# A change to a kernel

A Trainium2 kernel in raw Bass. Each change is traced through the code before it is run; then its result is given, and at the end why.

## The kernel

This version passes the check below. Parts that the changes do not touch are left out, as marked.

~~~python
from contextlib import ExitStack
import concourse.bass as bass
from concourse import mybir
F32 = mybir.dt.float32
BF16 = mybir.dt.bfloat16
I32 = mybir.dt.int32
ALU = mybir.AluOpType
ACT = mybir.ActivationFunctionType
AX = mybir.AxisListType.X
P = 128
D = 64
DE = 32
EJ = 4
EW = EJ * D
ER = 2 * EJ
EC = ER * D
EG = P * EJ
R = 16
RD = R * D
# ... lines 20 to 26 left out
MAGIC = float(0x5F3759DF)
NEWTON = 10
XS = 6
# ... lines 30 to 36 stand in the diff
        self.sem, self.incs = sem, incs
    def after(self, step, k=None):
        return step * self.incs + (self.incs if k is None else k)
    def part(self, eng, step, k):
        if step >= 0:
            eng.wait_ge(self.sem, step * self.incs + k)
# ... lines 43 to 54 stand in the diff
    def all_done(self, eng, steps):
        for s in range(max(0, steps - len(self.sems)), steps):
            self.done(eng, s)
def program(nc, t, out):
# ... lines 59 to 61 left out
    NS = N // STEP
# ... lines 63 to 66 left out
    S = NS + 1
    G = NG + 1
    PAIRS = NS // 2 + 1
    H1, H2 = 80, 96
    with ExitStack() as ctx:
        def sb(name, shape, dt=F32):
            return ctx.enter_context(nc.sbuf_tensor(name, shape, dt))
# ... lines 74 to 77 left out
        def stage(name, incs=1):
            return Stage(sem(name), incs)
        def slots(name, n, incs=16):
            return Slots([sem(f"{name}{q}") for q in range(n)], incs)
        agg_rows = nc.dram_tensor("agg_rows", (N, D), F32).ap()
# ... lines 83 to 89 stand in the diff
        fold = sb("fold", [P, D])
        ones = sb("ones", [P, P])
        twos = sb("twos", [P, P])
# ... lines 93 to 108 left out
        bn = sb("bn", [P, 2, D])
# ... lines 110 to 114 left out
        first = sb("first", [P, G * EJ])
        xt = [sb(f"xt{q}", [P, RD]) for q in range(XS)]
# ... lines 117 to 122 left out
        gout = [sb(f"gout{q}", [P, RD]) for q in range(2)]
        r_junk, zero = rb[0], rb[1]
        rsum = sb("rsum", [P, 2 * S])
        rsq = sb("rsq", [P, S])
        stat = sb("stat", [P, 5, 2 * R + 2 * ER])
        flat = gout[1]
# ... lines 129 to 135 left out
        agg = sb("agg", [P, G * EW])
        xe = [sb(f"xe{q}", [P, EC]) for q in range(4)]
        ec = [sb(f"ec{q}", [P, EC]) for q in range(4)]
        esq = [sb(f"esq{q}", [P, EC]) for q in range(2)]
        rr = [sb(f"rr{q}", [P, EC]) for q in range(6)]
        prod = sb("prod", [P, EW])
        score = [sb(f"score{q}", [P, EJ]) for q in range(2)]
        weighted = [sb(f"weighted{q}", [P, EJ, D + 1]) for q in range(2)]
        sums = [sb(f"sums{q}", [D + 1, EG]) for q in range(2)]
        heT = [sb(f"heT{q}", [P, EG]) for q in range(2)]
        inv = [sb(f"inv{q}", [P, EJ]) for q in range(2)]
        ragg = [sb(f"ragg{q}", [P, EW]) for q in range(2)]
# ... lines 148 to 159 stand in the diff
        x_ring = [sb(f"x_ring{q}", [P, EC]) for q in range(2)] + [gout[0][:, 0:EC], gout[0][:, EC:2 * EC]]
        agg_ring = [sb(f"agg_ring{q}", [P, EW]) for q in range(RS)]
        bncol = sb("bncol", [P, 2])
        bnz = sb("bnz", [P, 2, D])
        bne = sb("bne", [P, 2, D])
        bnw = heT[0][:, :].rearrange("p (i d) -> p i d", d=D)
# ... lines 166 to 177 left out
        s_b = sem("vector_bias_parts")
        s_put = sem("put_indices_ready")
        s_zero = sem("agg_rows_zeroed")
# ... lines 181 to 187 stand in the diff
        A_inv = stage("deviations_inverted", NEWTON + 1)
        A_h = stage("h_ready")
        A_t = stage("h_transposed", 2)
        A_ht = stage("hT_copied", 2)
        A_r = stage("r_product", 2)
        A_relu = stage("r_ready", 2)
        A_rsq = stage("r_squared")
# ... lines 195 to 201 stand in the diff
        E_ss = stage("edge_squares_summed")
        E_inv = stage("edge_deviations_inverted", NEWTON + 1)
        E_h = stage("edge_h_ready")
# ... lines 205 to 214 left out
        E_st = slots("edge_r_stored", 6)
        E_f = stage("agg_ready", 3)
        E_ra = stage("agg_times_r")
        E_asq = stage("agg_squared")
# ... lines 219 to 226 stand in the diff
        B_f = stage("x2_centered", 3)
        B_sq = stage("x2_squared")
        B_ss = stage("x2_squares_summed")
        B_inv = stage("x2_deviations_inverted", NEWTON + 1)
        B_h = stage("h2_ready")
        B_y = slots("h2_added_to_x2", CS)
        B_t = stage("h2_transposed", 2)
        B_ht = stage("h2T_copied", 2)
        B_c = stage("c_product", 2)
# ... lines 236 to 249 stand in the diff
        C_sq = stage("edge_x2_squared")
        C_ss = stage("edge_x2_squares_summed")
        C_inv = stage("edge_x2_deviations_inverted", NEWTON + 1)
# ... lines 253 to 266 left out
        C_put = slots("final_rows_scattered", 4, 16 * EJ)
# ... lines 268 to 272 left out
        def nodes_of(s):
            return P if s < NS else PT
        def edges_of(g):
            return P if g < NG else PT
# ... lines 277 to 280 left out
        def is_step(s):
            return 0 <= s < S
        def is_group(g):
            return 0 <= g < G
        def blocks(a, p):
            return a if p == P else a.rearrange("f (k n) -> f k n", n=P)[:, :, 0:p]
        def rows(a):
            return a.rearrange("p (r d) -> p r d", d=D)
        def side(a, k):
            return a.rearrange("p (j s d) -> p j s d", s=2, d=D)[:, :, k, :]
        def per_row(a, n=D):
            return a.unsqueeze(2).broadcast_to([a.shape[0], a.shape[1], n])
        def cols(a, w):
            return a.unsqueeze(1).broadcast_to([a.shape[0], w, a.shape[1]])
        def agg_of(g, p):
            return agg[0:p, g * EW:(g + 1) * EW]
# ... lines 297 to 300 left out
        def _(sp):
            def load_x(s):
                A_ctr.done(sp, s - XS)
                p = nodes_of(s)
                sp.dma_start(xt[s % XS][0:p, :], dense_rows(x, s)).then_inc(A_x.of(s), 16)
# ... lines 306 to 317 left out
            def store_r(s):
# ... lines 319 to 323 left out
                sp.dma_start(o, i).then_inc(A_st.of(s), 16)
# ... lines 325 to 329 left out
            def stash_x(n0, n1):
                for n in range(n0, n1):
                    g = group_of(n)
                    p = edges_of(g)
                    sp.wait_ge(G_x.of(n), G_x.after(n))
                    sp.dma_start(edge_x[g][0:p, :], x_ring[n % RS][0:p, :]).then_inc(X_st.of(n), 16)
            stashed = 0
            for i in range(PAIRS):
                a = 2 * i
                for s in (a + XS, a + XS + 1):
                    if is_step(s):
                        load_x(s)
                for s in (a - 2, a - 1):
                    if is_step(s):
# ... lines 344 to 346 left out
                due = i + 1
                stash_x(stashed, due)
                stashed = due
            def load_edge_x(n):
                E_ctr.done(sp, n - 4)
                sp.wait_ge(X_st.of(n), X_st.after(n))
                g = group_of(n)
                p = edges_of(g)
                sp.dma_start(xe[n % 4][0:p, :], edge_x[g][0:p, :]).then_inc(E_x.of(n), 16)
            def load_same(to, a, g, k, p0, p1, loaded):
                c = edges_of(g) * EJ
                sp.dma_start(to[p0:p1, 0:c], a[g * EG:g * EG + c].unsqueeze(0).broadcast_to([p1 - p0, c]))\
                  .then_inc(loaded.of(k), 16)
# ... lines 360 to 362 left out
            def store_edge_r(n):
# ... lines 364 to 366 left out
                sp.dma_start(edge_r[g][0:p, :], rr[n % 6][0:p, :]).then_inc(E_st.of(n), 16)
            def zero_rows(s):
                p = nodes_of(s)
# ... lines 370 to 373 left out
            store_r(S - 1)
            for i in range(PAIRS + 1):
                a = 2 * i
                due = min(G, max(PAIRS + 4 * (i + 1) // 3, a + 6))
                stash_x(stashed, due)
                stashed = due
                for n in (a, a + 1):
# ... lines 381 to 384 left out
                    for z in (2 * n, 2 * n + 1):
                        if is_step(z):
# ... lines 387 to 389 left out
            def load_rows(s):
                if s < XS:
                    sp.wait_ge(A_ctr.sem, A_ctr.after(S - 1))
                B_st.done(sp, s - XS)
                p = nodes_of(s)
                sp.dma_start(xt[s % XS][0:p, :], dense_rows(x, s)).then_inc(B_x.of(s), 16)
            def load_r(s):
                if s < 2:
                    sp.wait_ge(A_rsq.sem, A_rsq.after(S - 1))
                    A_st.all_done(sp, S)
                B_rb.done(sp, s - 2)
# ... lines 401 to 419 stand in the diff
                q = (g % 4) * DE
                sp.dma_start(attr[q:q + DE, 0:c], eaT[:, g * EG:g * EG + c]).then_inc(C_ea.of(g), 16)
            def load_prev(g):
                C_ms.done(sp, g - MS)
                if g < 2:
                    sp.wait_ge(E_scan.sem, E_scan.after(G - 1))
                elif g < MS:
                    sp.wait_ge(B_rt.sem, B_rt.after(S - 1))
# ... lines 428 to 439 stand in the diff
                load_r(s)
            for s in range(4, XS):
                load_rows(s)
            for i in range(PAIRS + 1):
                a = 2 * i
                for s in (a + 2, a + 3):
                    if is_step(s):
                        load_r(s)
# ... lines 448 to 473 stand in the diff
            B_st.all_done(sp, S)
            C_put.all_done(sp, G)
        @block.gpsimd
        def _(pool):
            A = nc.gpsimd
            A.memset(ident[:, :], 0.0).then_inc(s_c, 1)
            A.memset(ones[:, :], 1.0)
            A.memset(twos[:, :], 2.0)
            A.memset(ones16[:, :], 1.0)
            pool.wait_ge(s_c, 1)
            A.affine_select(out=ident[:, :], in_=ident[:, :], compare_op=ALU.not_equal, fill=1.0,
# ... lines 485 to 489 left out
            def gather(to, table, idx, signal):
                A.indirect_dma_start(to, None, table[:, :], bass.IndirectOffsetOnAxis(ap=idx, axis=0),
                                     bounds_check=limit, oob_is_err=False).then_inc(signal, 16)
            def scatter(table, idx, rows_of, signal):
                A.indirect_dma_start(table[:, :], bass.IndirectOffsetOnAxis(ap=idx, axis=0), rows_of, None,
                                     bounds_check=limit, oob_is_err=False).then_inc(signal, 16)
            def gather_x(n):
                g = group_of(n)
                p = edges_of(g)
                X_st.done(pool, n - RS)
                waits_end()
                for j in range(EJ):
                    for k, idx in enumerate((dst_idx, src_idx)):
                        c = (2 * j + k) * D
                        gather(x_ring[n % RS][0:p, c:c + D], x, idx_of(idx, g, j, p), G_x.of(n))
            def put_agg(n):
# ... lines 506 to 510 left out
                for j in range(EJ):
                    scatter(agg_rows, idx_of(put_first, g, j, p), agg_of(g, p)[:, j * D:(j + 1) * D], G_p.of(n))
            def gather_agg(g):
                p = edges_of(g)
                Y_st.done(pool, g - RS)
# ... lines 516 to 530 stand in the diff
                pool.wait_ge(C_fin.sem, C_fin.after(g))
                waits_end()
                for j in range(EJ):
                    scatter(out, idx_of(put_last, g, j, p), agg_of(g, p)[:, j * D:(j + 1) * D], C_put.of(g))
            for n in range(G):
                if n == 0:
                    pool.wait_ge(s_idx, 16)
                gather_x(n)
            pool.wait_ge(s_put, 2)
# ... lines 540 to 562 stand in the diff
            def inverse_sqrt(total, tmp, n_mean, eps, done):
                v, y, a = tmp
                done(V.tensor_scalar(v, total, n_mean, eps, ALU.mult, ALU.add))
                done(V.tensor_scalar(y.bitcast(I32), v.bitcast(I32), -0.5, MAGIC, ALU.mult, ALU.add))
                for _ in range(3):
                    done(V.scalar_tensor_tensor(out=a, in0=y, scalar=-0.5, in1=y, op0=ALU.mult, op1=ALU.mult))
                    done(V.tensor_tensor(a, a, v, ALU.mult))
                    done(V.scalar_tensor_tensor(out=y, in0=a, scalar=1.5, in1=y, op0=ALU.add, op1=ALU.mult))
            def in_stage(st, step):
                k = [0]
                def done(ins):
                    k[0] += 1
                    ins.then_inc(st.sem, 1)
                    st.part(dve, step, k[0])
# ... lines 577 to 580 left out
            def setup_weights():
# ... lines 582 to 590 left out
                for i in range(3):
                    for b in range(2):
                        V.tensor_copy(bias16[32 * i:32 * i + 1, b, :, :],
                                      cols(bias_part[32 * i:32 * i + 1, i, b, :], K)).then_inc(s_b, 1)
                dve.wait_ge(s_c, 2)
                V.tensor_tensor(fold[:, :], ident[:, 0:D], ident[:, D:P], ALU.add).then_inc(s_b, 1)
            def setup_same():
# ... lines 598 to 606 left out
                V.tensor_scalar(first[:, :], same_prev, -1.0, 1.0, ALU.mult, ALU.add).then_inc(s_v, 1)
                V.scalar_tensor_tensor(out=put_first[:, :], in0=same_prev, scalar=float(BEYOND), in1=dst_idx,
                                       op0=ALU.mult, op1=ALU.add).then_inc(s_put, 1)
                V.scalar_tensor_tensor(out=put_last[:, :], in0=same_next, scalar=float(BEYOND), in1=dst_idx,
                                       op0=ALU.mult, op1=ALU.add).then_inc(s_put, 1)
# ... lines 612 to 614 left out
            def sum_squares(total, squares, squared, step, st):
                squared.done(dve, step)
                V.tensor_reduce(total, rows(squares), AX, ALU.add).then_inc(st.sem, 1)
# ... lines 618 to 621 left out
            def subtract_mean(tile, source, total, st, step, k):
                V.tensor_reduce(total, rows(source), AX, ALU.add).then_inc(st.sem, 1)
                st.part(dve, step, k)
                V.scalar_tensor_tensor(out=rows(tile), in0=per_row(total), scalar=-1.0 / D, in1=rows(source),
                                       op0=ALU.mult, op1=ALU.add).then_inc(st.sem, 1)
            def relu_scale(tile, source, deviation, st):
                V.scalar_tensor_tensor(out=tile, in0=source, scalar=0.0, in1=per_row(deviation), op0=ALU.max,
                                       op1=ALU.mult).then_inc(st.sem, 1)
# ... lines 630 to 634 left out
            def center(s):
                p = nodes_of(s)
                dve.wait_ge(A_x.of(s), A_x.after(s))
# ... lines 638 to 656 left out
            def edge_center(n):
                p = edges_of(group_of(n))
                dve.wait_ge(E_x.of(n), E_x.after(n))
# ... lines 660 to 662 left out
            def edge_score(n):
# ... lines 664 to 668 left out
                V.tensor_tensor(rows(prod[0:p, :]), side(t_, 0), side(t_, 1), ALU.mult).then_inc(E_sc.sem, 1)
                dve.wait_ge(E_sc.sem, E_sc.after(n, 1))
                E_exp.done(dve, n - 2)
                V.tensor_reduce(score[n % 2][0:p, :], rows(prod[0:p, :]), AX, ALU.add).then_inc(E_sc.sem, 1)
# ... lines 673 to 678 left out
            def edge_scan(n):
                c = edges_of(group_of(n)) * EJ
                dve.wait_ge(E_wt.sem, E_wt.after(n))
                dve.wait_ge(E_sm.of(n), E_sm.after(n))
# ... lines 683 to 685 left out
                V.tensor_tensor_scan(sums[n % 2][:, 0:c][:, ::-1], same[n % 2][0:D + 1, 0:c][:, ::-1],
                                     bank(4 + n % 2)[0:D + 1, 0:c][:, ::-1], carry,
                                     ALU.mult, ALU.add).then_inc(E_scan.sem, 1)
            def edge_finish(n):
# ... lines 690 to 694 left out
                here = rows(agg_of(g, p))
                V.reciprocal(i_, acc[:, :, D]).then_inc(E_f.sem, 1)
                dve.wait_ge(E_f.sem, E_f.after(n, 1))
                V.tensor_tensor(i_, i_, first[0:p, g * EJ:(g + 1) * EJ], ALU.mult).then_inc(E_f.sem, 1)
                dve.wait_ge(E_f.sem, E_f.after(n, 2))
                V.tensor_tensor(here, acc[:, :, 0:D], per_row(i_), ALU.mult).then_inc(E_f.sem, 1)
# ... lines 701 to 708 left out
            for i in range(PAIRS + 2):
# ... lines 710 to 736 left out
            dve.wait_ge(A_relu.sem, A_relu.after(S - 1))
            dve.wait_ge(A_rsq.sem, A_rsq.after(S - 1))
            link(V.tensor_reduce(bncol[:, 0:1], rsum[:, :], AX, ALU.add))
            link(V.tensor_reduce(bncol[:, 1:2], rsq[:, :], AX, ALU.add))
            for k in range(2):
                link(V.tensor_scalar(bnz[:, k, :], fold[:, :], bncol[:, k:k + 1], None, ALU.mult))
            assert c[0] == BN_PARTS
            dve.wait_ge(E_stat.sem, E_stat.after(G - 1))
            link(V.tensor_reduce(bne[:, :, :], bank_sum.rearrange("p (k j d) -> p k d j", k=2, d=D), AX, ALU.add))
            dve.wait_ge(s_bnp, 1)
            mean, m2, var, v_, y_, a_, tmp = (bnw[:, i, :] for i in range(7))
            link(V.tensor_tensor(bne[:, :, :], bne[:, :, :], bank(4)[:, 0:P].rearrange("p (k d) -> p k d", d=D),
                                 ALU.add))
            link(V.tensor_scalar(bnw[:, 0:2, :], bne[:, :, :], 1.0 / N, None, ALU.mult))
            link(V.tensor_tensor(tmp, mean, mean, ALU.mult))
            link(V.tensor_tensor(var, m2, tmp, ALU.subtract))
            inverse_sqrt(var, (v_, y_, a_), 1.0, BN_EPS, link)
            link(V.tensor_tensor(bn[:, 0, :], bn_in[:, 0, :], y_, ALU.mult))
            link(V.tensor_tensor(tmp, mean, bn[:, 0, :], ALU.mult))
            link(V.tensor_tensor(bn[:, 1, :], bn_in[:, 1, :], tmp, ALU.subtract))
            for k in range(2):
                link(V.tensor_tensor(bnz[:, k, :], fold[:, :], bn[:, k, :], ALU.mult))
            link(V.tensor_reduce(bn2[:, :], bnz[:, :, :], AX, ALU.add))
            assert c[0] == BN_DONE
            def setup_fill():
# ... lines 762 to 766 left out
                V.tensor_tensor(fill_b[0:D, 0:D], ident[0:D, 0:D], bn[0:D, 0, :], ALU.mult).then_inc(s_fill, 1)
                for k in range(2):
                    V.tensor_copy(fill_b[D:D + 1, k * D:(k + 1) * D], bn[D:D + 1, 1, :]).then_inc(s_fill, 1)
            def x2_center(s):
                p = nodes_of(s)
                here = xt[s % XS][0:p, :]
                dve.wait_ge(B_x.of(s), B_x.after(s))
                dve.wait_ge(B_rt.sem, B_rt.after(s))
                V.tensor_tensor(here, W[0][0:p, :], here, ALU.add).then_inc(B_f.sem, 1)
                dve.wait_ge(B_f.sem, B_f.after(s, 1))
                B_t.done(dve, s - CS)
# ... lines 778 to 784 stand in the diff
                    x2_center(s)
# ... lines 786 to 791 stand in the diff
                    invert(i, nodes_of(pair[-1]), 0, R * len(pair), B_inv, B_ss, pair[-1])
                for s in pair:
# ... lines 794 to 808 stand in the diff
                dve.wait_ge(C_sm.of(g), C_sm.after(g))
                C_as.done(dve, g - 2)
                C_fs.done(dve, g - 1)
                carry = fillT[1 - g % 2][0:D, EG - 1:EG] if g else 0.0
                V.tensor_tensor_scan(fillT[g % 2][0:D, 0:c_], mask[g % MS][0:D, 0:c_], bank(0)[0:D, 0:c_], carry,
                                     ALU.mult, ALU.add).then_inc(C_fs.sem, 1)
            def edge_x2(g):
                p = edges_of(g)
                dve.wait_ge(C_as.sem, C_as.after(g))
# ... lines 818 to 820 left out
            def edge_h2(g):
                p = edges_of(g)
                t_ = ec[g % 4][0:p, :]
                relu_scale(rows(t_), rows(t_), estat(3, g, p), C_h)
                dve.wait_ge(C_h.sem, C_h.after(g, 1))
                dve.wait_ge(C_xd.sem, C_xd.after(g))
                here = rows(agg_of(g, p))
                V.tensor_tensor(here, here, side(t_, 0), ALU.add).then_inc(C_h.sem, 1)
            def message_scan(g):
                c_ = edges_of(g) * EJ
                dve.wait_ge(C_g2.sem, C_g2.after(g))
                dve.wait_ge(C_sm.of(g), C_sm.after(g))
# ... lines 833 to 835 left out
                V.tensor_tensor_scan(pairT[g % 4][D:P, 0:c_], mask[g % MS][D:P, 0:c_], m2T[g % 2][D:P, 0:c_], carry,
                                     ALU.mult, ALU.add).then_inc(C_ms.sem, 1)
            def edge_final(g):
                p = edges_of(g)
                here = rows(agg_of(g, p))
                dve.wait_ge(C_bt.sem, C_bt.after(g // 2))
# ... lines 842 to 849 stand in the diff
                pair = [g for g in (a, b) if is_group(g)]
                if is_group(a - 4):
                    message_scan(a - 4)
# ... lines 853 to 856 left out
                if is_group(b - 4):
                    message_scan(b - 4)
                if b in pair:
# ... lines 860 to 867 stand in the diff
                    sum_squares(estat(1, g, p), esq[g % 2][0:p, :], C_sq, g, C_ss)
                if pair:
# ... lines 870 to 877 stand in the diff
            A = nc.scalar
            act.wait_ge(s_w, 16)
            def square(s, ready, summed, st):
                p = nodes_of(s)
                ready.done(act, s)
                summed.done(act, s - 2)
                A.activation(sq[s % 2][0:p, :], xc[s % CS][0:p, :], ACT.Square).then_inc(st.sem, 1)
            def copy_hT(s, ready, taken, st):
                p = nodes_of(s)
                for b in range(2):
# ... lines 888 to 891 left out
                    A.activation(blocks(hT[:, c], p), blocks(src_bank[:, c], p), ACT.Copy).then_inc(st.sem, 1)
            def relu_r(s):
                p = nodes_of(s)
                A_st.done(act, s - 2)
                A_rsq.done(act, s - 2)
                for b in range(2):
                    c = slice(b * HALF, (b + 1) * HALF)
                    act.wait_ge(A_r.sem, A_r.after(s, b + 1))
                    A.activation(blocks(rT[s % 2][:, c], p), blocks(W[1][:, c], p), ACT.Relu, bias=bres2[:, :],
                                 accum_out=rsum[:, 2 * s + b:2 * s + b + 1]).then_inc(A_relu.sem, 1)
            def square_r(s):
                p = nodes_of(s)
                act.wait_ge(A_relu.sem, A_relu.after(s))
                A_rsq.done(act, s - 1)
                A.activation(blocks(r_junk[:, :], p), blocks(rT[s % 2][:, :], p), ACT.Square,
                             accum_out=rsq[:, s:s + 1]).then_inc(A_rsq.sem, 1)
            for i in range(PAIRS + 1):
                a, b = 2 * i, 2 * i + 1
                if is_step(a - 2):
                    copy_hT(a - 2, A_t, A_r, A_ht)
                if is_step(a):
                    square(a, A_ctr, A_ss, A_sq)
                if is_step(a - 2):
                    relu_r(a - 2)
                if is_step(b):
                    square(b, A_ctr, A_ss, A_sq)
                if is_step(a - 1):
                    copy_hT(a - 1, A_t, A_r, A_ht)
                if is_step(a - 2):
                    square_r(a - 2)
                if is_step(a - 1):
                    relu_r(a - 1)
                    square_r(a - 1)
            def edge_square(n, p, ready, summed, st):
                ready.done(act, n)
                summed.done(act, n - 2)
                A.activation(esq[n % 2][0:p, :], ec[n % 4][0:p, :], ACT.Square).then_inc(st.sem, 1)
            def edge_exp(n):
# ... lines 930 to 932 left out
                A.activation(weighted[n % 2][0:p, :, D], score[n % 2][0:p, :], ACT.Exp, bias=shift[0:p, :])\
                 .then_inc(E_exp.sem, 1)
            def copy_heT(n):
# ... lines 936 to 938 left out
                A.activation(blocks(heT[n % 2][:, :], p), blocks(bank(6), p), ACT.Copy).then_inc(E_tc.sem, 1)
            def relu_edges(n):
                p = edges_of(group_of(n))
                act.wait_ge(E_r.sem, E_r.after(n))
                E_st.done(act, n - 6)
                E_ra.done(act, n - 6)
                A.activation(rr[n % 6][0:p, :], bank(7)[0:p, :], ACT.Relu).then_inc(E_relu.sem, 1)
            def square_agg(n):
# ... lines 947 to 950 left out
                A.activation(aggsq[n % 2][0:p, :], agg_of(g, p), ACT.Square).then_inc(E_asq.sem, 1)
# ... lines 952 to 964 left out
            def norm_r(s):
                p = nodes_of(s)
                act.wait_ge(B_r.of(s), B_r.after(s))
                B_rt.done(act, s - 2)
                if s < 2:
                    act.wait_ge(A_rsq.sem, A_rsq.after(S - 1))
                    act.wait_ge(s_zero, 16 * S)
# ... lines 972 to 980 left out
            def gelu_out(s, b):
# ... lines 982 to 985 left out
                A.activation(gout[s % 2][0:p, c], bank(6 + b)[0:p, :], ACT.Gelu).then_inc(B_og.sem, 1)
            def copy_h2T(s, b):
# ... lines 988 to 991 left out
                A.activation(blocks(hT[:, c], p), blocks(W[1][:, c], p), ACT.Copy).then_inc(B_ht.sem, 1)
# ... lines 993 to 1024 left out
            def copy_edge(g):
# ... lines 1026 to 1029 left out
                if g == 0:
                    act.wait_ge(B_ss.sem, B_ss.after(S - 1))
                A.activation(pairT[g % 4][:, 0:c], bank(3)[:, 0:c], ACT.Copy).then_inc(C_tc.sem, 1)
            def copy_dst_x2(g):
                p = edges_of(g)
                act.wait_ge(C_f.sem, C_f.after(g))
                A.activation(rows(agg_of(g, p)), side(bank(1 + g % 2)[0:p, :], 0), ACT.Copy).then_inc(C_xd.sem, 1)
            def edge_gelu1(g):
# ... lines 1038 to 1040 left out
                A.activation(m1T[g % 2][0:H1, 0:c], bank(5)[0:H1, 0:c], ACT.Gelu, bias=bm1[:, :]).then_inc(C_g1.sem, 1)
# ... lines 1042 to 1047 left out
            def edge_gelu_c(g):
# ... lines 1049 to 1051 left out
                if g == 0:
                    act.wait_ge(B_rb.sem, B_rb.after(S - 1))
# ... lines 1054 to 1089 left out
        def _(pe):
            T = nc.tensor
# ... lines 1092 to 1124 left out
            def conv_product(n):
# ... lines 1126 to 1128 left out
                if n < 2:
                    pe.wait_ge(A_ht.sem, A_ht.after(S - 1))
# ... lines 1131 to 1141 left out
            def edge_r_product(n):
# ... lines 1143 to 1148 left out
                T.matmul(bank(7)[0:p, :], ones16[:, 0:p], b_res, start=False, stop=True).then_inc(E_r.sem, 1)
            def edge_stats(n):
# ... lines 1151 to 1154 left out
                if n == 0:
                    pe.wait_ge(A_relu.sem, A_relu.after(S - 1))
# ... lines 1157 to 1184 left out
            def transpose_r(s):
                p = nodes_of(s)
# ... lines 1187 to 1190 left out
                for k in range(K):
                    ins = T.transpose(W[0][0:p, k * P:(k + 1) * P], rb[s % 2][:, k * P:k * P + p], ident[:, :])
# ... lines 1193 to 1199 left out
            def c_product(s, b):
                p = nodes_of(s)
# ... lines 1202 to 1206 left out
                for i in range(2):
                    ins = T.matmul(blocks(bank(4 + i)[0:H2, :], p), wc1_node[i * D:i * D + D, :],
                                   blocks(hT[i * D:i * D + D, b * HALF:(b + 1) * HALF], p), start=True, stop=True)
                ins.then_inc(B_c.sem, 1)
            def out_product(s, b):
                p = nodes_of(s)
                to = bank(6 + b)
                pe.wait_ge(B_cg.sem, B_cg.after(s, b + 1))
                B_og.part(pe, s - 1, b + 1)
                for i in range(8):
                    T.matmul(to[0:p, i * D:i * D + D], cT[b][:, i % 2, (i // 2) * P:(i // 2) * P + p],
                             wc2[:, :], start=(i == 0), stop=False)
                T.matmul(to[0:p, :], ones16[:, 0:p], b_out, start=False, stop=True).then_inc(B_o.sem, 1)
            for i in range(PAIRS + 1):
                a, b = 2 * i, 2 * i + 1
                p, q = a - 2, a - 1
                if is_step(p):
# ... lines 1224 to 1226 left out
                if is_step(a):
                    transpose_r(a)
                if is_step(p):
                    c_product(p, 1)
                    out_product(p, 0)
                if is_step(q):
                    transpose_h2(q, 0)
                if is_step(b):
                    transpose_r(b)
                if is_step(p):
                    out_product(p, 1)
                if is_step(q):
# ... lines 1239 to 1243 left out
            def fill_transpose(g):
                p = edges_of(g)
                C_fs.done(pe, g - 1)
                if g == 0:
                    pe.wait_ge(B_f.sem, B_f.after(S - 1, 1))
                for j in range(EJ):
                    ins = T.transpose(bank(0)[0:D, j:p * EJ:EJ], agg_of(g, p)[:, j * D:(j + 1) * D], ident[0:p, 0:p])
                ins.then_inc(C_ft.sem, 1)
            def sum_edges(g):
                p = edges_of(g)
# ... lines 1254 to 1267 stand in the diff
                                   start=False, stop=(j == EJ - 1))
                ins.then_inc(C_as.sem, 1)
            def transpose_pair(g):
# ... lines 1271 to 1273 left out
                if g == 0:
                    pe.wait_ge(B_ht.sem, B_ht.after(S - 1))
                for j in range(EJ):
                    ins = T.transpose(bank(3)[:, j:p * EJ:EJ], ec[g % 4][0:p, j * P:(j + 1) * P], ident[0:p, 0:p])
                ins.then_inc(C_t.sem, 1)
            def message1(g):
                c = edges_of(g) * EJ
                k = (g % 4) * DE
                pe.wait_ge(C_ea.of(g), C_ea.after(g))
                C_g1.done(pe, g - 1)
                if g == 0:
                    pe.wait_ge(B_cg.sem, B_cg.after(S - 1))
                T.matmul(bank(5)[0:H1, 0:c], wm1_edge[k:k + DE, :], attr[k:k + DE, 0:c], start=True, stop=False)
                pe.wait_ge(C_tc.sem, C_tc.after(g))
                T.matmul(bank(5)[0:H1, 0:c], wm1[:, :], pairT[g % 4][:, 0:c], start=False, stop=True)\
                 .then_inc(C_m1.sem, 1)
            def message2(g):
# ... lines 1291 to 1293 left out
                T.matmul(bank(0)[D:P, 0:c], wm2[:, D:P], m1T[g % 2][0:H1, 0:c], start=True, stop=True)\
                 .then_inc(C_m2.sem, 1)
            def edge_c(g):
# ... lines 1297 to 1299 left out
                T.matmul(bank(4)[0:H2, 0:c], wc1[:, :], pairT[g % 4][:, 0:c], start=True, stop=True)\
                 .then_inc(C_c.sem, 1)
            def pair_out(k):
                C_og.done(pe, k - 1)
                if k == 0:
                    pe.wait_ge(B_og.sem, B_og.after(S - 1))
                for g in range(2 * k, min(2 * k + 2, G)):
# ... lines 1307 to 1309 left out
                    ins = T.matmul(bank(6)[h:h + D, 0:c], wc2[:, :], ecT[g % 2][0:H2, 0:c], start=True, stop=True)
                ins.then_inc(C_o.sem, 1)
            def pair_back(k):
# ... lines 1313 to 1316 left out
                if k == 0:
                    pe.wait_ge(B_og.sem, B_og.after(S - 1))
                for j in range(EJ):
                    ins = T.transpose(bank(7)[0:p, j * P:j * P + w], outT[k % 2][0:w, j:c:EJ], ident[0:w, 0:w])
# ... lines 1321 to 1326 left out
            for i in range(PAIRS + 3):
# ... lines 1328 to 1391 left out
def edge_layout(src, dst):
    import numpy as np
    E = len(src)
    G = -(-E // EG)
# ... lines 1396 to 1426 left out
~~~

## The check

Each version is built for the chip and then run in the instruction-level simulator with its race detector on. The run must end, and the outputs must be finite and agree with the reference within bounds. A version can fail by a data race, a semaphore race, a deadlock, NaN or inf, wrong values, a read of memory that it has not written, or a refusal by the build. The simulator fills memory that was never written with NaN and refuses most reads of bytes that still belong to an earlier tile.

## Change 1, to the kernel above

~~~diff
--- before.py
+++ after.py
@@ -30,7 +30,6 @@
 CS = 3
 RS = 4
 PUTS_AHEAD = 36
-FIN_LAG = 2
 MS = 8
 class Stage:
     def __init__(self, sem, incs=1):
@@ -43,12 +42,12 @@
     def done(self, eng, step):
         self.part(eng, step, self.incs)
 class Slots:
-    def __init__(self, sems, incs=16, first=0):
-        self.sems, self.incs, self.first = sems, incs, first
+    def __init__(self, sems, incs=16, before=0):
+        self.sems, self.incs, self.before = sems, incs, before
     def of(self, step):
-        return self.sems[(self.first + step) % len(self.sems)]
+        return self.sems[(self.before + step) % len(self.sems)]
     def after(self, step):
-        return ((self.first + step) // len(self.sems) + 1) * self.incs
+        return ((self.before + step) // len(self.sems) + 1) * self.incs
     def done(self, eng, step):
         if step >= 0:
             eng.wait_ge(self.of(step), self.after(step))
@@ -83,7 +82,6 @@
         r_rows = nc.dram_tensor("r_rows", (S, P, RD), F32).ap()
         edge_x = nc.dram_tensor("edge_x", (G, P, EC), F32).ap()
         edge_r = nc.dram_tensor("edge_r", (G, P, EC), F32).ap()
-        edge_agg = nc.dram_tensor("edge_agg", (G, P, EW), F32).ap()
         prev_row = nc.dram_tensor("prev_row", (E,), F32).ap()
         next_row = nc.dram_tensor("next_row", (E,), F32).ap()
         ident = sb("ident", [P, P])
@@ -148,12 +146,10 @@
         aggsq = [sb(f"aggsq{q}", [P, EW]) for q in range(2)]
         same = [sb(f"same{q}", [P, EG]) for q in range(2)]
         mask = [same[0], same[1]] + [t_[:, q * EG:(q + 1) * EG] for t_ in (rb[0], rb[1], xc[0]) for q in range(2)]
-        ga = [weighted[q][:, :, :].rearrange("p j d -> p (j d)")[:, 0:EW] for q in range(2)]
-        ga += [prod, sb("ga3", [P, EW])]
         fillT = sums
         fill_b = sb("fill_b", [D + 1, 2 * D])
         attr = sb("attr", [P, EG])
-        m1T, m2T = heT, rr[4:6]
+        m1T, m2T = heT, xe[0:2]
         ecT = [rT[0][:, q * EG:(q + 1) * EG] for q in range(2)]
         outT = [rT[1][:, q * EG:(q + 1) * EG] for q in range(2)]
         pairT = [sq[q // 2][:, (q % 2) * EG:(q % 2 + 1) * EG] for q in range(4)]
@@ -181,7 +177,7 @@
         s_bnd = sem("bn_vector")
         s_bnp = sem("bn_summed")
         s_fill = sem("fill_constants")
-        A_x = slots("x_loaded", XS)
+        A_x = slots("rows_loaded", XS)
         A_ctr = stage("centered", 2)
         A_sq = stage("squared")
         A_ss = stage("squares_summed")
@@ -195,7 +191,7 @@
         A_st = slots("r_stored", 2)
         G_x = slots("edge_x_gathered", RS, 16 * ER)
         X_st = slots("edge_x_stashed", RS)
-        E_x = slots("edge_x_loaded", 4)
+        E_x = slots("edge_rows_loaded", 6)
         E_sm = slots("same_next_loaded", 2)
         E_ctr = stage("edge_centered", 2)
         E_sq = stage("edge_squared")
@@ -219,8 +215,8 @@
         E_stat = stage("edge_stats_added")
         G_p = slots("agg_scattered", 4, 16 * EJ)
         G_a = slots("edge_agg_gathered", RS, 16 * EJ)
-        Y_st = slots("edge_agg_stashed", RS)
-        B_x = Slots(A_x.sems, first=S)
+        Y_st = slots("agg_added_to_edge_r", RS)
+        B_x = Slots(A_x.sems, before=S)
         B_r = slots("r_loaded", 2)
         B_rb = stage("r_normed")
         B_rt = stage("r_transposed")
@@ -236,14 +232,15 @@
         B_cg = stage("c_gelu", 2)
         B_o = stage("out_product", 2)
         B_og = stage("out_gelu", 2)
-        B_fin = slots("out_gelu_added", XS)
+        B_fin = stage("final_row_ready")
         B_st = slots("final_rows_stored", XS)
-        C_ld = slots("edge_rows_loaded", 4, 48)
+        C_ld = Slots(E_x.sems, before=G)
+        C_x = slots("edge_x_added", 4)
         C_ea = slots("edge_attr_loaded", 4)
         C_sm = slots("same_prev_loaded", MS)
         C_ft = stage("agg_transposed")
         C_fs = stage("agg_filled")
-        C_ra = stage("edge_r_scaled", 2)
+        C_ra = stage("edge_r_scaled")
         C_as = stage("edge_x2_summed")
         C_xd = stage("dst_x2_copied")
         C_f = stage("edge_x2_centered", 2)
@@ -401,19 +398,16 @@
                 p = nodes_of(s)
                 sp.dma_start(blocks(rT[s % 2][:, :], p), blocks(r_rows[s], p)).then_inc(B_r.of(s), 16)
             def store_final(s):
-                sp.wait_ge(B_fin.of(s), B_fin.after(s))
+                sp.wait_ge(B_fin.sem, B_fin.after(s))
                 p = nodes_of(s)
                 sp.dma_start(dense_rows(out, s), xt[s % XS][0:p, :]).then_inc(B_st.of(s), 16)
             def load_edges(g):
-                C_as.done(sp, g - 4)
+                C_as.done(sp, g - 6)
                 sp.wait_ge(Y_st.of(g), Y_st.after(g))
-                if g < 4:
-                    E_st.all_done(sp, G)
+                if g < 6:
                     sp.wait_ge(E_stat.sem, E_stat.after(G - 1))
                 p = edges_of(g)
-                sp.dma_start(xe[g % 4][0:p, :], edge_x[g][0:p, :]).then_inc(C_ld.of(g), 16)
-                sp.dma_start(rr[g % 4][0:p, :], edge_r[g][0:p, :]).then_inc(C_ld.of(g), 16)
-                sp.dma_start(ga[g % 4][0:p, :], edge_agg[g][0:p, :]).then_inc(C_ld.of(g), 16)
+                sp.dma_start(rr[g % 6][0:p, :], edge_r[g][0:p, :]).then_inc(C_ld.of(g), 16)
             def load_attr(g):
                 C_m1.done(sp, g - 4)
                 c = edges_of(g) * EJ
@@ -428,12 +422,6 @@
                     sp.wait_ge(B_t.sem, B_t.after(S - 1))
                     B_y.all_done(sp, S)
                 load_same(mask[g % MS], prev_row, g, g, 0, P, C_sm)
-            def stash_agg(g0, g1):
-                for g in range(g0, g1):
-                    p = edges_of(g)
-                    sp.wait_ge(G_a.of(g), G_a.after(g))
-                    sp.dma_start(edge_agg[g][0:p, :], agg_ring[g % RS][0:p, :]).then_inc(Y_st.of(g), 16)
-            stashed = 0
             for s in range(4):
                 load_rows(s)
             for s in range(2):
@@ -448,26 +436,21 @@
                 if i == PAIRS - 1:
                     for g in range(2):
                         load_prev(g)
-                    for g in range(4):
-                        load_attr(g)
+                    for g in range(6):
+                        if g < 4:
+                            load_attr(g)
                         load_edges(g)
                 for s in (a - 2, a - 1):
                     if is_step(s):
                         store_final(s)
                     if i > 0 and is_step(s + XS):
                         load_rows(s + XS)
-                due = min(G, max(stashed, a - 1 - G + PUTS_AHEAD))
-                stash_agg(stashed, due)
-                stashed = due
             for i in range(PAIRS + 1):
                 a = 2 * i
-                due = min(G, stashed + 3)
-                stash_agg(stashed, due)
-                stashed = due
                 if i == 0:
                     for g in range(2, 4):
                         load_prev(g)
-                for g, do in ((a + 4, load_prev), (a + 5, load_prev), (a + 4, load_edges), (a + 5, load_edges),
+                for g, do in ((a + 4, load_prev), (a + 5, load_prev), (a + 6, load_edges), (a + 7, load_edges),
                               (a + 4, load_attr), (a + 5, load_attr)):
                     if is_group(g):
                         do(g)
@@ -516,15 +499,19 @@
                 waits_end()
                 for j in range(EJ):
                     gather(agg_ring[g % RS][0:p, j * D:(j + 1) * D], agg_rows, idx_of(src_idx, g, j, p), G_a.of(g))
+            def add_agg(g):
+                p = edges_of(g)
+                pool.wait_ge(G_a.of(g), G_a.after(g))
+                A.dma_start(side(edge_r[g][0:p, :], 1), rows(agg_ring[g % RS][0:p, :]), accum_op=ALU.add)\
+                 .then_inc(Y_st.of(g), 16)
+            def add_x(g):
+                p = edges_of(g)
+                C_ra.done(pool, g)
+                A.dma_start(rr[g % 6][0:p, :], edge_x[g][0:p, :], accum_op=ALU.add).then_inc(C_x.of(g), 16)
             def add_h2(s):
                 p = nodes_of(s)
                 pool.wait_ge(B_h.sem, B_h.after(s))
                 A.dma_start(xt[s % XS][0:p, :], xc[s % CS][0:p, :], accum_op=ALU.add).then_inc(B_y.of(s), 16)
-            def add_out(s):
-                p = nodes_of(s)
-                pool.wait_ge(B_og.sem, B_og.after(s))
-                pool.wait_ge(B_y.of(s), B_y.after(s))
-                A.dma_start(xt[s % XS][0:p, :], gout[s % 2][0:p, :], accum_op=ALU.add).then_inc(B_fin.of(s), 16)
             def put_final(g):
                 p = edges_of(g)
                 C_put.done(pool, g - 4)
@@ -540,23 +527,36 @@
             pool.wait_ge(s_zero, 16 * S)
             for n in range(PUTS_AHEAD):
                 put_agg(n)
-            for s in range(S + FIN_LAG):
-                if is_step(s):
-                    add_h2(s)
-                if is_step(s - FIN_LAG):
-                    add_out(s - FIN_LAG)
+            for s in range(S):
+                add_h2(s)
                 n = PUTS_AHEAD + s
                 if is_group(n):
                     put_agg(n)
                 if n == G:
                     G_p.all_done(pool, G)
+                    E_st.all_done(pool, G)
                 if is_group(n - G):
                     gather_agg(n - G)
-            for g in range(S + FIN_LAG + PUTS_AHEAD - G, G):
-                gather_agg(g)
-            B_st.all_done(pool, S)
+                if is_group(n - G - 2):
+                    add_agg(n - G - 2)
+            ahead = S + PUTS_AHEAD - G
+            last = G - ahead + 1
+            put = 0
             for g in range(G):
-                put_final(g)
+                add_x(g)
+                if is_group(g + ahead):
+                    gather_agg(g + ahead)
+                if is_group(g + ahead - 2):
+                    add_agg(g + ahead - 2)
+                if g == last:
+                    B_st.all_done(pool, S)
+                due = min(g - 9, 2 * (g - last))
+                while put < due:
+                    put_final(put)
+                    put += 1
+            while put < G:
+                put_final(put)
+                put += 1
         @block.vector
         def _(dve):
             V = nc.vector
@@ -778,7 +778,13 @@
                 B_y.done(dve, s - CS)
                 B_sq.done(dve, s - 2)
                 subtract_mean(xc[s % CS][0:p, :], here, dstat(0, s, p), B_f, s, 2)
-            for i in range(PAIRS):
+            def final_rows(s):
+                p = nodes_of(s)
+                here = xt[s % XS][0:p, :]
+                dve.wait_ge(B_og.sem, B_og.after(s))
+                dve.wait_ge(B_y.of(s), B_y.after(s))
+                V.tensor_tensor(here, here, gout[s % 2][0:p, :], ALU.add).then_inc(B_fin.sem, 1)
+            for i in range(PAIRS + 1):
                 a, b = 2 * i, 2 * i + 1
                 pair = [s for s in (a, b) if is_step(s)]
                 for s in pair:
@@ -786,6 +792,8 @@
                 if a in pair:
                     p = nodes_of(a)
                     sum_squares(dstat(1, a, p), sq[0][0:p, :], B_sq, a, B_ss)
+                if is_step(a - 2):
+                    final_rows(a - 2)
                 if b in pair:
                     sum_squares(dstat(1, b, P), sq[1][:, :], B_sq, b, B_ss)
                 if pair:
@@ -794,15 +802,15 @@
                     p = nodes_of(s)
                     t_ = rows(xc[s % CS][0:p, :])
                     relu_scale(t_, t_, dstat(3, s, p), B_h)
+                if is_step(a - 1):
+                    final_rows(a - 1)
                 if i == 1:
                     setup_fill()
             def scale_r(g):
                 p = edges_of(g)
-                here = rows(rr[g % 4][0:p, :])
+                here = rows(rr[g % 6][0:p, :])
                 dve.wait_ge(C_ld.of(g), C_ld.after(g))
                 V.tensor_tensor(here, here, cols(bn[0:p, 0, :], ER), ALU.mult).then_inc(C_ra.sem, 1)
-                here = rows(ga[g % 4][0:p, :])
-                V.tensor_tensor(here, here, cols(bn[0:p, 0, :], EJ), ALU.mult).then_inc(C_ra.sem, 1)
             def fill_scan(g):
                 c_ = edges_of(g) * EJ
                 dve.wait_ge(C_ft.sem, C_ft.after(g))
@@ -842,8 +850,9 @@
                 dve.wait_ge(C_h.sem, C_h.after(g))
                 V.tensor_tensor(here, side(bank(7)[0:p, :], g % 2), here, ALU.add).then_inc(C_fin.sem, 1)
             dve.wait_ge(s_fill, 6)
+            for g in range(4):
+                scale_r(g)
             for g in range(2):
-                scale_r(g)
                 fill_scan(g)
             for i in range(PAIRS + 3):
                 a, b = 2 * i, 2 * i + 1
@@ -860,8 +869,9 @@
                     edge_x2(b)
                 if is_group(b - 6):
                     edge_final(b - 6)
+                if is_group(a + 4):
+                    scale_r(a + 4)
                 if is_group(a + 2):
-                    scale_r(a + 2)
                     fill_scan(a + 2)
                 for g in pair:
                     p = edges_of(g)
@@ -870,8 +880,9 @@
                     invert(i, P, 2 * R, 2 * R + ER * len(pair), C_inv, C_ss, pair[-1])
                 for g in pair:
                     edge_h2(g)
+                if is_group(b + 4):
+                    scale_r(b + 4)
                 if is_group(b + 2):
-                    scale_r(b + 2)
                     fill_scan(b + 2)
         @block.scalar
         def _(act):
@@ -1254,14 +1265,11 @@
                 to = bank(1 + g % 2)[0:p, :]
                 C_f.done(pe, g - 2)
                 C_xd.done(pe, g - 2)
-                pe.wait_ge(C_ld.of(g), C_ld.after(g))
                 if g == 0:
                     pe.wait_ge(B_ht.sem, B_ht.after(S - 1))
                     pe.wait_ge(s_fill, 6)
-                T.matmul(to, ident[0:p, 0:p], xe[g % 4][0:p, :], start=True, stop=False)
-                pe.wait_ge(C_ra.sem, C_ra.after(g))
-                T.matmul(side(to, 1), ident[0:p, 0:p], rows(ga[g % 4][0:p, :]), start=False, stop=False)
-                T.matmul(to, ident[0:p, 0:p], rr[g % 4][0:p, :], start=False, stop=False)
+                pe.wait_ge(C_x.of(g), C_x.after(g))
+                T.matmul(to, ident[0:p, 0:p], rr[g % 6][0:p, :], start=True, stop=False)
                 pe.wait_ge(C_fs.sem, C_fs.after(g))
                 for j in range(EJ):
                     ins = T.matmul(to[:, j * P:(j + 1) * P], fillT[g % 2][0:D + 1, j:p * EJ:EJ], fill_b[:, :],
~~~

### Trace

1. Hunks in order.
- `FIN_LAG` goes. `Slots.first` is renamed `before`. DRAM `edge_agg` goes.
- `ga` goes (it used `weighted`, `prod`, `ga3`). `m2T` moves from `rr[4:6]` to `xe[0:2]`.
- `E_x` gets 6 semaphores. `B_fin` becomes a `Stage`. `C_ld = Slots(E_x.sems, before=G)` with 16 per load. New `C_x` has 4 slots. `C_ra` has one increment.
- SP: `store_final` waits `B_fin.sem`. `load_edges` loads only `rr[g % 6]`, six ahead. `stash_agg` goes.
- Pool: new `add_agg` (SBUF to DRAM `edge_r`, accumulating) and `add_x` (DRAM to `rr`, accumulating). `add_out` goes, and `put_final` is interleaved.
- DVE: new `final_rows`, and `scale_r` runs four ahead on `rr` only.
- PE: `sum_edges` uses one matmul from `rr`, after `C_x`.

2. Sizes. N is not printed. `nodes_of` and `edges_of` share `PT`, and `dstat(1, b, P)` wants even NS. G = S = 49 fits, so PAIRS = 25, `ahead` = 36 and `last` = 14. These serve as trial numbers.

3. Arithmetic. Before, the bank got xe + bn·ga on side 1 + bn·rr. Now `edge_r` side 1 gets agg, `scale_r` forms bn·(r+agg), and `add_x` adds x. `gather_x` uses column `(2 * j + k) * D` with k = 1 for src, and `agg_ring` is gathered by `src_idx`, so `side(..., 1)` matches. The sum is the same up to rounding. `start=True` on the `rr` matmul covers the full [p, 512] bank, and the fill matmuls accumulate onto it.

4. Accumulating DMAs are legal only from GpSimd, as the Trainium skill's DMA page states. Both are issued from `nc.gpsimd`, all dtypes are F32, and neither destination names an element twice.

5. That page also warns that an accumulate loses any write landing between its read and write. For `edge_r[g]`, are the plain stores done? `E_st.all_done(pool, G)` sits at n == G (s = 13), and the first `add_agg(0)` is at s = 15. It closes. SP issues those stores before phase B, so this wait blocks nothing cyclically.

6. The removed `E_st.all_done(sp, G)` protected `rr` from overwrite under a store. Now `load_edges` waits `Y_st.of(g)`, whose DMA was issued after the pool's `E_st.all_done`. Other `rr` readers of phase A feed the statistics, and `E_stat.after(G - 1)` is still waited for g < 6.

7. Pool schedule. s = 48 gives n = 84: `gather_agg(35)`, `add_agg(33)`. Main g = 0: gather 36, add 34. g = 12: gather 48. g = 14: add 48. Nothing is missed. `gather_agg(g)` waits `Y_st` of g-4, and that add was issued two trips earlier. `G_a` of g is waited in `add_agg(g)` before gather g+4 increments the same semaphore. `Y_st` increments of g+4 start only after those of g are complete, so a late SP wait is met by the right ones.

8. `C_ld` shares `E_x.sems`: edge loads take steps 0..48 and C loads take 49 on. Step 49 uses semaphore 1 with threshold (49//6+1)·16 = 144. Semaphore 1 had steps 1, 7, ..., 43, which is 8 increments = 128. It agrees. `edge_center` waited all earlier ones before `E_stat` is complete. Load g+6 needs `C_as(g)`, which follows `C_x(g)`, `C_ra(g)` and the `C_ld(g)` wait.

9. Phase A now has 6 semaphores over 4 `xe` buffers. `E_ctr.done(sp, n - 4)` guards the buffers, and reuse at n+6 is later still.

10. `C_x` has 4 slots while `rr` has 6. Can `add_x(g+4)` increment while `add_x(g)` is in flight? Each posts +1 from 16 engines, so mixed counts would be a real fault. `add_x(g+4)` waits `C_ra(g+4)`. On DVE, `scale_r(a + 4)` stands after `edge_x2(b)`, which waits `C_as(b)`, and PE reaches that only after waiting `C_x(a)`. `scale_r(b + 4)` is later, after `C_x(b)`. Example: `scale_r(4)` follows `C_as(1)`. The first four have fresh semaphores. It closes.

11. `add_x` source `edge_x[g]`: the X_st stash was waited in `load_edge_x`, then `E_x` by DVE, then `C_ra` to the pool. `rr[g % 6]` is read by PE only after `C_x`, and reloaded only after `C_as.done(sp, g - 6)`.

12. `m2T` in `xe[0:2]`: each is [P, 512], equal to EG. C no longer loads `xe`, and the last readers were phase A centring on DVE, with phase B in between. `rr[4:6]` are now loaded at i = 24 of phase B. No printed alias uses them; lines 166-177 are left out.

13. `final_rows(s)` waits `B_og` and `B_y(s)`, then writes `xt`, and SP waits `B_fin`. `gout` reuse in `gelu_out` has its waits left out; a `B_fin.done(act, s - 2)` call would work on either class. `B_y` has 3 slots: at `final_rows(a-2)`, `add_h2(a+1)` has not been allowed, since `B_h(a+1)` comes later on DVE. At `final_rows(a-1)`, the sharer is a+2, later again.

14. Cycle through `final_rows(a-2)`? It needs out_product(a-2), thus h2(a-2), made one trip earlier. PE's `transpose_h2(q, 0)` and `transpose_r(b)` come before `out_product(p, 1)`. They need h2(a-1) from the previous trip and `B_f(a, 1)`, and DVE has done both centrings before it waits. `gelu_out(a-2)` may need `B_fin(a-4)`, done in trip i-1. No cycle is visible. Last trip i = 25 runs `final_rows(48)`.

15. SP at i = 24 issues `load_edges(0..5)` before its stores. `Y_st(5)` comes at s = 20, and `add_h2(20)` is long satisfied. In C, `load_edges(a + 6)` waits `C_as(a)`, and DVE needs that load in trip i+1.

16. `put_final`: at g = 14 `B_st.all_done` is waited with due = 0, and g = 15 puts 0 and 1. After `add_x(g)`, puts reach at most g-10. `edge_final(h)` runs in the trip with groups up to h+7, and PE may be a pair ahead at h+9. `add_x(h+10)` is already issued, so no cycle. The tail loop puts the rest.

17. Weighing. The riskiest new access is the four-slot `C_x` over accumulating DMAs, closed by `scale_r(a + 4)` following `edge_x2(b)`. Next is the accumulate on `edge_r`, closed by `E_st.all_done(pool, G)`. Unseen `gelu_out` waits and aliases leave some doubt. The forecast is that the version passes.

Verdict before the run: it passes the check (chance of passing: 82 in 100).

### Result

The version passed the check. It also gave the right result on a Trainium2 chip.

## Why change 1 passed

A near version failed with a semaphore race:

~~~text
SemaphoreRace: SP (I-1051) increments semaphore 115:rows_loaded1 from 272 to 288 and is not ordered after DVE (I-7734)'s wait for it >= 272, which can be met by SP (I-1017) (incremented it to 272) and also by this update: on hardware the wait may pass after either.
~~~

From that version to this one:

~~~diff
--- before.py
+++ after.py
@@ -192,5 +192,5 @@
         G_x = slots("edge_x_gathered", RS, 16 * ER)
         X_st = slots("edge_x_stashed", RS)
-        E_x = slots("edge_x_loaded", 4)
+        E_x = slots("edge_rows_loaded", 6)
         E_sm = slots("same_next_loaded", 2)
         E_ctr = stage("edge_centered", 2)
@@ -235,5 +235,5 @@
         B_fin = stage("final_row_ready")
         B_st = slots("final_rows_stored", XS)
-        C_ld = Slots(A_x.sems, before=2 * S)
+        C_ld = Slots(E_x.sems, before=G)
         C_x = slots("edge_x_added", 4)
         C_ea = slots("edge_attr_loaded", 4)
~~~

The easiest place to break is the reused semaphore set behind `C_ld`. The checker's message points to the rule: an increment that could also meet an earlier wait must be ordered after that wait, or after the increments that the wait counts.

Here `C_ld = Slots(E_x.sems, before=G)`. The earlier waits on those six semaphores are the `E_x` waits in `edge_center`. For g < 6, `load_edges` waits `E_stat.after(G - 1)`, which comes after all of them. For later g, `C_as.done(sp, g - 6)` follows `C_x`, `C_ra` and DVE's `C_ld` wait on the same semaphore. Six semaphores match the six loads in flight.

The near version differs only in `C_ld = Slots(A_x.sems, before=2 * S)` and four `E_x` semaphores. The edge loads then continued the counts that `x2_center` still waits on through `B_x`. At `i == PAIRS - 1` SP issues `load_edges(0..5)`. `E_stat` and `Y_st` do not order these after DVE's last `B_x` waits, nor after the completion of the loads that those waits count.

The message shows this on `rows_loaded1`: the wait for 272 could also be met by the update to 288. 272 is the 17th increment, step 1 + 16·6 = 97. With S = 49 (likely, not printed) that is `B_x` step 48, and 288 is step 103, `load_edges(5)`.

The trace in hindsight. The forecast was right. Step 8 decided it, with the `E_stat` wait noted in step 6: it tied the shared `E_x` semaphores to the finished `edge_center` waits and matched the threshold, 144 after 8 increments = 128. Step 10 closed the four `C_x` slots soundly.



S = G = 49 in step 2 was a trial guess; the message's count fits it for S but does not prove it. Step 12 (aliases), step 13 (`gelu_out`), step 14 (PE waits) and step 16 (`edge_final` order) rest partly on left-out lines. The simulator pass and the correct chip result settle those doubts for this input.

To carry over. When a later phase reuses a semaphore set, find the last wait of the earlier user on each semaphore, and the line that orders it, or the increments that it counts, before the first new increment. Check too that the set has at least as many semaphores as loads in flight, where each load is waited for by itself.
